# A change to a kernel

A Trainium2 kernel in Tile. Each change is traced through the code before it is run; then its result is given, and at the end why.

## The inputs

From the reference program:

~~~python
kernel_name = 'mk_gnn_preln_d2_gnn_r8_89a80f'
~~~

The reference program's inputs, by name, type and shape:

~~~text
x: float32 [6250, 64]
src: int32 [206250]
dst: int32 [206250]
edge_attr_64: float32 [206250, 64]
edge_weight: float32 [206250]
L0_gnn_W1: float32 [128, 64]
L0_gnn_b1: float32 [64]
L0_gnn_W2: float32 [64, 64]
L0_gnn_b2: float32 [64]
L0_gnn_U1: float32 [128, 64]
L0_gnn_c1: float32 [64]
L0_gnn_U2: float32 [64, 64]
L0_gnn_c2: float32 [64]
~~~

## The kernel

This version passes the check below. Parts that the changes do not touch are left out, as marked.

~~~python
from contextlib import ExitStack
import numpy as np
import concourse.bass as bass
from concourse import mybir
from concourse.masks import make_identity
from concourse._compat import with_exitstack
F32 = mybir.dt.float32
BF16 = mybir.dt.bfloat16
F16 = mybir.dt.float16
I16 = mybir.dt.int16
I32 = mybir.dt.int32
AF = mybir.ActivationFunctionType
ALU = mybir.AluOpType
AX = mybir.AxisListType
PSUM = bass.MemoryType.PSUM
DRAM = bass.MemoryType.DRAM
P = 128
D = 64
W = 64
CT = 16
HC = CT // 2
SC = 4 * CT
# ... lines 23 to 32 stand in the diff
CF = 2
TR = 11
GBUF = 5
FILL = 2
SLICE = 5
HP = 800
GB = (4, 4, 8, 8, 8, 8)
EQ = 231
A_END = 0.84
SINGLE = 3
QC = 4 * BC
UC = 64
# ... lines 45 to 47 left out
class Dims:
    def __init__(self, n, e):
        self.n, self.e = n, e
        self.nb = -(-n // P)
        self.np_ = self.nb * P
        self.t = -(-e // P)
        self.nch = -(-(self.t + 2) // CT)
        self.tp = self.nch * CT
        self.nsc = -(-self.tp // SC)
        self.ep = self.tp * P
        self.nchunk = -(-self.np_ // BC)
        self.out_shape = (2 * D, (self.nchunk + 1) // 2, BC)
        self.banks, b = [], 0
        for k in (4, 2, 1):
            while b + k <= self.nb - (SINGLE if k > 1 else 0):
                self.banks.append((b, k))
# ... lines 64 to 66 left out
        self.bank_of = np.repeat(np.arange(self.nbank), [n for _, n in self.banks])
        self.npair = self.np_ // 2
        c = (np.arange(self.tp) + 0.5) * P * n / e
        self.ws = np.clip(np.round((c - W / 2) / 2) * 2, 0, self.np_ - W).astype(np.int64)
# ... lines 71 to 74 left out
def host_inputs(x, src, dst, edge_attr_64, edge_weight, dm):
# ... lines 76 to 90 left out
    tiles = lambda a: np.ascontiguousarray(a.reshape(dm.tp, P).T)
    runs = lambda a: a.reshape(P, dm.tp)
    return {
# ... lines 94 to 103 left out
        "dst_r": np.ascontiguousarray(np.concatenate([runs(dq), np.append(runs(dq)[1:, 0], dq[-1:])[:, None]], 1)),
# ... lines 105 to 110 left out
def gnn(ctx: ExitStack, tc, dm: Dims, a, out):
    nc = tc.nc
    NB, NPD, TP, NCH, NCK, NPR = dm.nb, dm.np_, dm.tp, dm.nch, dm.nchunk, dm.npair
    BANKS = dm.banks
    NPB = -(-NPR // P)
    NU = NPD // UC
    UPC = BC // UC
    cp = ctx.enter_context(tc.tile_pool(name="cp", bufs=1))
    dr = ctx.enter_context(tc.tile_pool(name="dr", bufs=1, space=DRAM))
    st = ctx.enter_context(tc.tile_pool(name="st", bufs=2))
    ident = cp.tile([P, P], F32, name="ident")
    make_identity(nc, ident)
    iot_i = cp.tile([P, P], I32, name="iot_i")
    nc.gpsimd.iota(iot_i, pattern=[[1, P]], base=0, channel_multiplier=0)
    pb98_i = cp.tile([P, NPB], I32, name="pb98_i")
    nc.gpsimd.iota(pb98_i, pattern=[[2 * NB * P, NPB]], base=0, channel_multiplier=2 * NB)
    cmp_i = cp.tile([P, NB], I32, name="cmp_i")
    nc.gpsimd.iota(cmp_i, pattern=[[P, NB]], base=0, channel_multiplier=1)
    iot = cp.tile([P, P], F32, name="iot")
    ident16 = cp.tile([P, P], F16, name="ident16")
    iot4 = cp.tile([P, P, 4], F16, name="iot4")
    iev4 = cp.tile([P, W // 2, 4], F16, name="iev4")
    ones = cp.tile([P, 1], F32, name="ones")
    nc.gpsimd.memset(ones, 1.0)
    ones16 = cp.tile([P, 1], F16, name="ones16")
    nc.gpsimd.memset(ones16, 1.0)
    pb98 = cp.tile([P, NPB], F32, name="pb98")
# ... lines 138 to 143 stand in the diff
    wb = cp.tile([D + 1, D], F32, name="wb")
# ... lines 145 to 158 stand in the diff
    etab = dr.tile([dm.ep, 3], F32, name="etab")
    JS = NB - SINGLE
    adr = [dr.tile([dm.cols(k) // UC, P, JS, UC], F32, name=f"adr{k}") for k in range(NCK)]
    asd = [dr.tile([P, SINGLE, min(QC, NPD - q)], F32, name=f"asd{q}") for q in range(0, NPD, QC)]
    def gather(to, table, idx):
        nc.gpsimd.indirect_dma_start(
            out=to, out_offset=None, in_=table, in_offset=bass.IndirectOffsetOnAxis(ap=idx, axis=0)
        )
    gp = ctx.enter_context(tc.tile_pool(name="gp", bufs=GBUF))
    ip = ctx.enter_context(tc.tile_pool(name="ip", bufs=2))
    srcs = {}
    def load_src(k):
        if k < dm.nsc:
            srcs[k] = ip.tile([P, SC], I32, tag="src", name="src")
            nc.scalar.dma_start(srcs[k], a["src_c"][k])
    def gathers(c):
        if c == 0:
            load_src(0)
# ... lines 177 to 185 stand in the diff
    for first, end, step in OFFS:
        for c in range(max(8, int(first * NCH)), int(end * NCH) - 1, step):
            lead[c] = min(step, c - offs[-1]) if offs else step
            offs.append(c)
    gs = {c: gathers(c) for c in range(raw)}
    def half(k):
        return slice((k % 2) * D, (k % 2) * D + D)
    def layer_norm(x, k, tag, pool, sq_tag):
        s = st.tile([P, k], F32, tag=f"{tag}s", name=f"{tag}s", bufs=3)
        nc.vector.tensor_reduce(s, x, axis=AX.X, op=ALU.add)
        nc.vector.tensor_scalar(s, s, -1.0 / D, None, op0=ALU.mult)
        nc.vector.tensor_tensor(x, x, s[:, :, None].to_broadcast([P, k, D]), op=ALU.add)
        yield
        sq = pool.tile([P, k, D], F32, tag=sq_tag, name="lnsq")
        nc.scalar.activation(sq, x, AF.Square)
        yield
        ve = st.tile([P, k], F32, tag=f"{tag}ve", name=f"{tag}ve")
        nc.vector.tensor_reduce(ve, sq, axis=AX.X, op=ALU.add)
        nc.vector.tensor_scalar(ve, ve, 1.0 / D, EPS, op0=ALU.mult, op1=ALU.add)
        yield
        sd = st.tile([P, k], F32, tag=f"{tag}sd", name=f"{tag}sd")
        nc.scalar.activation(sd, ve, AF.Sqrt)
        yield
        r = root_end(k, tag, ve, sd)
        nc.vector.scalar_tensor_tensor(
            x, x, 0.0, r[:, :, None].to_broadcast([P, k, D]), op0=ALU.max, op1=ALU.mult
        )
    def root_end(k, tag, ve, sd):
        r = st.tile([P, k], F32, tag=f"{tag}r", name=f"{tag}r")
        nc.vector.reciprocal(r, sd)
        q = st.tile([P, k], F32, tag=f"{tag}q", name=f"{tag}q")
        nc.vector.tensor_tensor(q, r, r, op=ALU.mult)
        nc.vector.tensor_tensor(q, q, ve, op=ALU.mult)
        nc.vector.tensor_scalar(q, q, -0.5, 1.5, op0=ALU.mult, op1=ALU.add)
        nc.vector.tensor_tensor(r, r, q, op=ALU.mult)
        return r
    def rstd_of(mv, k, tag):
        ve = st.tile([P, k], F32, tag=f"{tag}ve", name=f"{tag}ve")
        nc.vector.tensor_scalar(ve, mv[:, :, 1], EPS, None, op0=ALU.add)
        sd = st.tile([P, k], F32, tag=f"{tag}sd", name=f"{tag}sd")
        nc.scalar.activation(sd, ve, AF.Sqrt)
        return lambda: rstd_end(mv, k, tag, ve, sd)
    def rstd_end(mv, k, tag, ve, sd):
        r = root_end(k, tag, ve, sd)
        nm = st.tile([P, k], F32, tag=f"{tag}nm", name=f"{tag}nm")
        nc.vector.scalar_tensor_tensor(nm, mv[:, :, 0], -1.0, r, op0=ALU.mult, op1=ALU.mult)
        return r, nm
    def stats(mv, s, tag):
        bs = st.tile([P, 6], F32, tag=f"{tag}bs", name=f"{tag}bs", bufs=4)
        nc.vector.bn_stats(bs, s)
        nc.vector.bn_aggr(mv, bs)
    def update_loads(k, pool):
        b0, nb = BANKS[k]
        n0, nk = b0 * P, nb * P
        hb = pool.tile([D, BC], F32, tag="hb", name="hb", bufs=1)
        q0, q1 = b0 // 2 * P, -(-(b0 + nb) // 2) * P
        for r in range(2):
            if nb > 1 or b0 % 2 == r:
                nc.sync.dma_start(
                    hb[:, :nk].rearrange("d (q r n) -> d q r n", r=min(2, nb), n=P)[:, :, r if nb > 1 else 0, :],
                    htd[half(r), q0:q1].rearrange("d (q n) -> d q n", n=P),
                )
# ... lines 248 to 259 stand in the diff
            nc.tensor.matmul(
                pn[:, i * D : (i + 1) * D], gt[:, i * P : (i + 1) * P], u2c, start=True, stop=True
            )
        xs = xb[:, :nb, :]
        nc.vector.tensor_tensor(xs, pn[:, : nb * D].rearrange("p (b d) -> p b d", d=D), xs, op=ALU.add)
        mv = st.tile([P, nb, 2], F32, tag="umv", name="umv")
        for i in range(nb):
            stats(mv[:, i, :], xs[:, i, :], "u")
        rs = rstd_of(mv, nb, "u")
        r, nm = rs()
        for i in range(nb):
# ... lines 271 to 277 stand in the diff
        tc.tile_pool(name="pre", bufs=2) as pre,
        tc.tile_pool(name="prep", bufs=2, space=PSUM) as prep,
        tc.manual_schedule(engines={mybir.EngineType.DVE, mybir.EngineType.Activation, mybir.EngineType.PE}),
    ):
        x_nm = pre.tile([P, NB, D], F32, name="x_nm", bufs=1)
        groups = []
        for n in GB + (NB,):
            g0 = groups[-1][1] if groups else 0
            if g0 < NB:
                groups.append((g0, min(NB, g0 + n)))
        w1a, w1b = (cp.tile([P, P], F32, name=n) for n in ("w1a", "w1b"))
        for w in (w1a, w1b):
            nc.vector.memset(w, 0.0)
        warm = st.tile([P, 1], F32, tag="warm", name="warm", bufs=1)
        nc.scalar.activation(warm, ones, AF.Sqrt)
        def load_x(i):
            g0, g1 = groups[i]
            (nc.scalar if i % 2 else nc.sync).dma_start(x_nm[:, g0:g1, :], a["xb"][:, g0:g1, :])
        for i in range(len(groups)):
            load_x(i)
        for h in range(2):
# ... lines 299 to 304 stand in the diff
        nc.scalar.dma_start(wst, a["ws"].to_broadcast([P, TP]))
        for h in range(2):
            nc.sync.dma_start(w1b[half(h), half(h)], a["w1"][D : 2 * D])
        u1a = cp.tile([D, D], F32, name="u1a")
        nc.sync.dma_start(u1a, a["u1"][0:D])
        u1b = cp.tile([D, D], F32, name="u1b")
        nc.sync.dma_start(u1b, a["u1"][D : 2 * D])
        u2c = cp.tile([D + 1, D], F32, name="u2c")
        nc.sync.dma_start(u2c[:D], a["u2"])
        nc.sync.dma_start(u2c[D : D + 1], a["c2"])
        w2t = cp.tile([D, D + 1], F32, name="w2t")
        nc.sync.dma_start(w2t[:, :D], a["w2t"])
        nc.sync.dma_start(w2t[:, D : D + 1], a["b2"])
        c1 = cp.tile([D, 1], F32, name="c1")
# ... lines 319 to 323 left out
        def transpose(k):
            pt = prep.tile([P, BC], F32, tag="pt", name="pt", bufs=3)
            hb = hbs[k] = pre.tile([P, BC], F32, tag="hb", name="hb", bufs=3)
            for i, (b, n) in enumerate(pairs(k)):
                nc.tensor.transpose(
                    pt[: n * D, i * P : (i + 1) * P], x_nm[:, b : b + n, :].rearrange("p b d -> p (b d)"), ident
                )
            for n in (2, 1):
                js = [i for i, q in enumerate(pairs(k)) if q[1] == n]
                if js:
                    to = slice(js[0] * P, (js[-1] + 1) * P)
                    nc.scalar.copy(hb[: n * D, to], pt[: n * D, to])
                    nc.sync.dma_start(htd[: n * D, k * BC + to.start : k * BC + to.stop], hb[: n * D, to])
        def table(k):
            n8 = min(NB, 8 * k + 8) - 8 * k
            hb = hbs.pop(k)
            pp = prep.tile([P, 8, D], F32, tag="pp", name="pp")
            for i, (b, n) in enumerate(pairs(k)):
                nc.tensor.matmul(
                    pp[:, 2 * i : 2 * i + n, :],
                    hb[: n * D, i * P : (i + 1) * P],
                    w1a[: n * D, : n * D],
                    start=True,
                    stop=True,
                )
            tb = pre.tile([P, 8, D], F32, tag="tb", name="tb", bufs=3)
            nc.vector.tensor_tensor(
                tb[:, :n8, :], pp[:, :n8, :], b1b[:, None, :].to_broadcast([P, n8, D]), op=ALU.add
            )
# ... lines 353 to 358 stand in the diff
        for i in range(len(groups) + 3):
            step(i)
            step(i)
            step(i - 1)
            step(i - 1)
            step(i - 2)
# ... lines 365 to 370 left out
        assert kp == NK8
        nc.vector.tensor_copy(iot, iot_i)
        nc.vector.tensor_tensor(dsr16, di, wst, op=ALU.subtract)
        nc.vector.tensor_copy(iot4, iot[:, :, None].to_broadcast([P, P, 4]))
        nc.vector.tensor_scalar(iev4, iot4[:, : W // 2, :], 2.0, None, op0=ALU.mult)
        nc.vector.tensor_copy(ident16, ident)
        nc.vector.tensor_copy(pb98, pb98_i)
        nc.vector.tensor_copy(cmp16, cmp_i[:, :, None].to_broadcast([P, NB, 4]))
# ... lines 379 to 387 stand in the diff
            nc.vector.tensor_reduce(f1, v, axis=AX.X, op=red)
            nc.vector.tensor_scalar(fl[:, j : j + 1], f1, lim, None, op0=op)
        flag(0, dsr16, ALU.min, ALU.is_lt, 0.0)
        flag(1, dsr16, ALU.max, ALU.is_ge, float(W))
    def edge_tables(pool):
        nq = -(-TP // EQ)
        mm = pool.tile([P, 3, nq], F32, tag="mm", name="mm", bufs=1)
        for q in range(nq):
            x0, x1 = q * EQ, min(TP, (q + 1) * EQ)
            n = x1 - x0
            t = pool.tile([P, 8 * EQ + 1], F32, tag="ar", name="et")
# ... lines 399 to 402 left out
            nc.scalar.dma_start(dri, a["dst_r"][:, x0 : x1 + 1])
            nc.scalar.dma_start(sri, a["src_r"][:, x0:x1])
            nc.scalar.dma_start(wri, a["w_r"][:, x0:x1])
            nc.vector.tensor_scalar(hi, sri, 7, None, op0=ALU.arith_shift_right)
            nc.vector.scalar_tensor_tensor(e3[:, :, 1], dri[:, :n], float(NB), hi, op0=ALU.mult, op1=ALU.add)
            nc.vector.tensor_scalar(lo, sri, 127, None, op0=ALU.bitwise_and)
            nc.scalar.copy(e3[:, :, 0], lo)
            nc.vector.tensor_scalar(e3[:, :, 2], wri, WMAX, -WMAX, op0=ALU.min, op1=ALU.max)
            nc.sync.dma_start(etab.rearrange("(p t) c -> p t c", p=P)[:, x0:x1, :], e3)
            nc.vector.tensor_tensor(hi, dri[:, 1:], dri[:, :n], op=ALU.subtract)
            nc.vector.tensor_reduce(mm[:, 0, q : q + 1], hi, axis=AX.X, op=ALU.min)
            nc.vector.tensor_reduce(mm[:, 1, q : q + 1], wri, axis=AX.X, op=ALU.min)
            nc.vector.tensor_reduce(mm[:, 2, q : q + 1], wri, axis=AX.X, op=ALU.max)
        for j, (red, op, lim) in enumerate(
            ((ALU.min, ALU.is_lt, 0.0), (ALU.min, ALU.is_le, -WMAX), (ALU.max, ALU.is_ge, WMAX))
        ):
            f2 = pool.tile([P, 1], F32, tag="f2", name="f2")
            nc.vector.tensor_reduce(f2, mm[:, j, :], axis=AX.X, op=red)
            nc.vector.tensor_scalar(fl[:, 2 + j : 3 + j], f2, lim, None, op0=op)
    def windows(t, starts, unit):
        s, w = int(dm.ws[t]) // unit, W // unit
        res = []
        for k in range(len(starts) - 1):
            x0, x1 = max(s, starts[k]), min(s + w, starts[k + 1])
            if x0 < x1:
                res.append((k, x0 - starts[k], x1 - starts[k], x0 - s))
        return res
    nwin, pwin = {}, {}
    last = {}
    node_starts = [b0 * P for b0, _ in BANKS] + [NPD]
    pair_starts = list(range(0, NPR, BC)) + [NPR]
    for t in range(TP):
        nwin[t] = windows(t, node_starts, 1)
        for k, x0, x1, o in windows(t, pair_starts, 2):
            pwin.setdefault(k, []).append((t, x0, x1, o))
        for k, *_ in nwin[t]:
            last[k] = t
    with ExitStack() as fs:
        pool = lambda n, b, **k: fs.enter_context(tc.tile_pool(name=n, bufs=b, **k))
        ep = pool("ep", 4)
        op = pool("op", 2)
        og = pool("og", 2)
        late = ExitStack()
        ar = late.enter_context(tc.tile_pool(name="ar", bufs=AR))
        pp, lp, sg = (late.enter_context(tc.tile_pool(name=n, bufs=2)) for n in ("ppp", "lp", "sg"))
        psq = pool("psq", 1, space=PSUM)
        psg = pool("psg", 1, space=PSUM)
        psa = pool("psa", 2, space=PSUM)
# ... lines 451 to 469 stand in the diff
            ps = psd.tile([P, BC], F32, tag="pd", name="pr")
            groups = {}
            for t, *rest in pwin[k]:
                groups.setdefault(t // (4 * CT), []).append((t, *rest))
# ... lines 474 to 480 stand in the diff
                    .rearrange("p (q i) -> p q i", i=4)[:, :, None, :]
                    .to_broadcast([P, n // 4, W // 2, 4]),
                    iev4[:, None, :, :].to_broadcast([P, n // 4, W // 2, 4]),
                    op=ALU.is_lt,
                )
                for t, x0, x1, o in ws:
                    j = t - g * 4 * CT
                    nc.tensor.matmul(
                        ps[0:1, x0:x1],
                        ones16,
                        cm[:, j // 4, o : o + x1 - x0, j % 4],
                        start=new,
                        stop=True,
                        skip_group_check=True,
                    )
                    new = False
            bs = pp.tile([1, BC], F32, tag="bs", name="bs", bufs=1)
            nc.sync.dma_start(bs[:, :n_], a["base"][:, BC * k : BC * k + n_])
            nc.vector.tensor_tensor(bs[:, :n_], ps[0:1, :n_], bs[:, :n_], op=ALU.add)
            pc = psw.tile([P, BC], F32, tag="pw", name="pc")
            for i in range(-(-n_ // P)):
                m = min(P, n_ - i * P)
                nc.tensor.matmul(pc[:m, i : i + 1], bs[:, i * P : i * P + m], ones[0:1], start=True, stop=True)
                b = k * BC // P + i
                nc.vector.tensor_scalar(
# ... lines 506 to 511 stand in the diff
            gather(pg[:m].rearrange("p e c -> p (e c)"), etab, rpi[:m, b : b + 1])
            ets[b] = pg
        def pair_block(b):
            m = min(P, NPR - b * P)
            pg = ets[b]
            p16 = pp.tile([P, 4, P], F16, tag="p16", name="p16")
            nc.vector.tensor_copy(p16[:m, 0, :], pg[:m, :, 0])
            nc.vector.tensor_scalar(
                p16[:m, 1, :], pg[:m, :, 1], pb98[:m, b : b + 1], 2000.0, op0=ALU.subtract, op1=ALU.min
            )
            nc.vector.tensor_scalar(p16[:m, 2, :], pg[:m, :, 2], WS, None, op0=ALU.mult)
# ... lines 523 to 530 stand in the diff
                nc.tensor.transpose(pt[:, s, :m], p16[:m, s, :], ident16[:m, :m])
            et = pp.tile([P, 4, P], F16, tag="et", name="et")
            nc.scalar.copy(et[:, :, :m], pt[:, :, :m])
            ets[b] = et
        done_banks = 0
        avail = {}
# ... lines 537 to 546 left out
        def batch(u, h):
# ... lines 548 to 555 left out
            lt = lp.tile([P, 4, P, 4], F16, tag="lt", name="lt")
            nc.vector.tensor_tensor(
                lt,
                iot4[:, None, :, :].to_broadcast([P, 4, P, 4]),
                sl[0].to_broadcast([P, 4, P, 4]),
# ... lines 561 to 563 left out
            hk = lp.tile(hsh, F16, tag="hk", name="hk", bufs=1)
            nc.vector.tensor_tensor(
                hk, iot4[:, None, : 2 * NB, :].to_broadcast(hsh), sl[1].to_broadcast(hsh), op=ALU.is_equal
# ... lines 567 to 572 left out
            for q in range(4):
                fill(FILL)
                ps = psw.tile([P, NB, 8], F32, tag="pw", name="pw")
                for i in range(4):
                    to = ps[:, :, 2 * i : 2 * i + 2].rearrange("p h d -> p d h")
                    for s, w in enumerate(wh):
                        nc.tensor.matmul(
# ... lines 580 to 584 left out
                            skip_group_check=True,
# ... lines 586 to 599 left out
        def direct(u):
# ... lines 601 to 603 left out
            if nj:
# ... lines 605 to 609 left out
                to = outt[half(c), c // 2, ul * UC : (ul + 1) * UC]
# ... lines 611 to 625 left out
        def load(item, v):
            b, parts = item
            j0, nj = BANKS[b]
            for cs in parts:
                t = (tail or ar).tile([P, 4 * UPC, UC], F32, tag="ar", name="ar")
# ... lines 631 to 637 left out
                if b >= dm.single:
                    q, x = divmod(cs[0] * BC, QC)
# ... lines 640 to 642 left out
                if cs is not parts[-1]:
                    yield
        def take_load(it):
            v = {}
            loads.append(load(it, v))
            loaded.append((it, v))
        def dense(item, v):
            b, parts = item
            j0, nj = BANKS[b]
            for p in sorted({c // 2 for cs in parts for c in cs}):
                two = [c for cs in parts for c in cs if c // 2 == p]
                pd = psd.tile([P, BC], F32, tag="pd", name="pd")
                for j in range(nj):
                    for c in two:
                        n = dm.cols(c)
                        nc.tensor.matmul(
                            pd[half(c), :n], h2[:, j0 + j, :], v[c][:, :, j, :], start=j == 0, stop=j == nj - 1
                        )
                    yield
                if len(two) == 2 and dm.cols(two[1]) == BC:
                    to = outt[:, two[0] // 2, :]
                    nc.vector.tensor_tensor(to, pd, to, op=ALU.add)
                else:
                    for c in two:
                        to = outt[half(c), c // 2, : dm.cols(c)]
                        nc.vector.tensor_tensor(to, pd[half(c), : dm.cols(c)], to, op=ALU.add)
        def finish(k, ac):
            nonlocal done_banks
# ... lines 671 to 678 stand in the diff
            for i in range(nb):
                nc.tensor.matmul(pd[half(c), i * P : (i + 1) * P], xb[:, i, :], ident, start=True, stop=True)
            done_banks = k + 1
            if not tail:
                queue.extend((k, c) for c in stored if avail[c] <= k < dm.single)
            to = outt[half(c), c // 2, o : o + nk]
            nc.vector.tensor_tensor(to, pd[half(c), :nk], to, op=ALU.add)
        def raw_rows(gh):
            for _ in layer_norm(gh, HC, "r", ar, "ar"):
                pass
            to = ar.tile([P, HC // 2 * P], F32, tag="ar", name="rawt")
            pt = psw.tile([P, BC], F32, tag="pw", name="pt")
            for i in range(HC // 2):
# ... lines 692 to 698 stand in the diff
        NPK = -(-NPR // BC)
        loads = []
        def tiles_of(c, h):
            n = max(0, min(HC, dm.t - c * CT - h * HC))
            return n, (n - OFF if c in offs and h == 1 else n)
        def load_ea(c, h):
            if c < NCH:
                n = HC // 2 * P
                eas[c, h] = ep.tile([P, n], F32, tag="ea", name="ea")
                i = nc.sync.dma_start(eas[c, h], a["ea_t"][c, :, h * n : (h + 1) * n]).ins
                with tc.issue_after(i):
                    some_loads((TL + h) // 2 if tail else 1)
        def q_products(c, h):
            n, ng = tiles_of(c, h)
            if not n:
# ... lines 714 to 763 stand in the diff
                    )
        k32s = {}
        def load_keys(c):
            n = OFF * P
            e0 = ((c + 1) * CT - OFF) * P
            k32s[c] = og.tile([P, n], I32, tag="k32", name="k32", bufs=1)
            nc.sync.dma_start(
                k32s[c], a["src_r"].rearrange("p t -> (p t)")[None, e0 : e0 + n].to_broadcast([P, n])
            )
        def product_gather(c):
            n = OFF * P
            k32 = k32s.pop(c)
            k16 = og.tile([P, n], I16, tag="k16", name="k16", bufs=1)
            nc.scalar.copy(k16, k32)
            kq = k16.rearrange("p (q i) -> p q i", i=4)[:, None, :, :]
            ps = psg.tile([P, n], F32, tag="pg", name="pgt")
            parts = list(range(0, NB, HG))
            for q, b0 in enumerate(parts):
                m = min(HG, NB - b0)
                sh = [P, m, n // 4, 4]
                o = og.tile([P, HG, n // 4, 4], F16, tag="ohg", name="ohg")
                if (q + 1) * NACT // len(parts) > q * NACT // len(parts):
                    sq = og.tile([P, HG, n], BF16, tag="sq", name="sq", bufs=1)
                    for i in range(m):
                        nc.scalar.activation(sq[:, i, :], k16, AF.Square, bias=cneg[:, b0 + i : b0 + i + 1])
                    nc.scalar.activation(
                        o[:, :m].rearrange("p m q i -> p m (q i)"), sq[:, :m, :], AF.Relu, bias=ones, scale=-1.0
                    )
                else:
                    nc.vector.tensor_tensor(
                        o[:, :m], kq.to_broadcast(sh), cmp16[:, b0 : b0 + m, None, :].to_broadcast(sh), op=ALU.is_equal
                    )
                for i in range(m):
                    nc.tensor.matmul(
                        ps,
                        tab16[:, b0 + i].rearrange("p s d -> p (s d)"),
# ... lines 800 to 804 left out
            g = og.tile([P, n], F32, tag="gtt", name="gtt", bufs=1)
# ... lines 806 to 852 left out
        fin = set()
        load_ea(0, 0)
        load_ea(0, 1)
        for c in range(NCH):
            units = list(range(upto[c - 1] if c else 0, upto[c]))
            if c >= raw:
                gs[c] = gathers(c)
            with tc.high_priority(offset=HP):
# ... lines 861 to 866 left out
                for k in sorted(acc):
                    assert len(acc) <= 2
                    if last[k] < (c + 1) * CT or c == NCH - 1:
                        finish(k, acc.pop(k))
# ... lines 871 to 874 left out
            if c == 0:
                edge_tables(ar)
# ... lines 877 to 879 left out
            for u in units:
                if u % 4 == 0:
                    pair_block(u // 4)
                batch(u, 0)
                batch(u, 1)
                store(u)
                fill(100)
                fills.append(direct(u))
            while gathered < min(NPB, 4 * min(c + 1, NPK)) and 4 * (gathered - 1) <= upto[c]:
# ... lines 889 to 895 stand in the diff
                    pace = -(-NPS // lead[o])
            advance_products(pace)
            for o in offs:
                if c + 1 + lead[o] == o:
                    load_keys(o)
            for h in range(2):
                load_ea(c + 1, h)
            for k in range(len(BANKS)):
                if k >= done_banks and k not in fin and last[k] < (c + 2) * CT and len(uloads) < 2:
                    uloads[k] = update_loads(k, op)
                    fin.add(k)
# ... lines 907 to 923 left out
    with ExitStack() as ss:
        sp = ss.enter_context(tc.tile_pool(name="sp", bufs=1))
        psg = ss.enter_context(tc.tile_pool(name="psg", bufs=2, space=PSUM))
        pss = ss.enter_context(tc.tile_pool(name="pss", bufs=2, space=PSUM))
        f1 = sp.tile([P, 1], F32, name="f1")
        nc.vector.tensor_reduce(f1, fl, axis=AX.X, op=ALU.add)
# ... lines 930 to 936 stand in the diff
            bas_i = sp.tile([P, NB], I32, name="bas_i")
            nc.gpsimd.iota(bas_i, pattern=[[P, NB]], base=0, channel_multiplier=0)
            bas = sp.tile([P, NB], F32, name="bas")
            nc.vector.tensor_copy(bas, bas_i)
            dst_i = sp.tile([P, TP], I32, name="dst_i")
            nc.sync.dma_start(dst_i, a["dst_t"])
            w_f = sp.tile([P, TP], F32, name="w_f")
            nc.sync.dma_start(w_f, a["w_t"])
            src_i = sp.tile([P, dm.nsc, SC], I32, name="src_i")
            nc.sync.dma_start(src_i, a["src_c"].rearrange("s p t -> p s t"))
            src_i = src_i.rearrange("p s t -> p (s t)")
            def one(first, cols, i, ea):
                r = sp.tile([P, D + 1], F32, tag="r", name="r")
                nc.vector.memset(r[:, D : D + 1], 1.0)
                g = sp.tile([P, D], F32, tag="sg", name="sg")
                gather(g, tab if first else tab2, cols["ic"][:, i : i + 1])
                if first:
                    pq = pss.tile([P, BC], F32, tag="pd", name="pq")
# ... lines 955 to 961 stand in the diff
                db = sp.tile([P, NB], F32, tag="db", name="db")
                nc.vector.tensor_tensor(db, cols["dc"][:, i : i + 1].to_broadcast([P, NB]), bas, op=ALU.subtract)
                for b0 in range(0, NB, BG):
                    b1 = min(NB, b0 + BG)
                    oh = sp.tile([P, BG, P], F32, tag="soh", name="soh", bufs=2)
                    nc.vector.tensor_tensor(
                        oh[:, : b1 - b0],
                        db[:, b0:b1, None].to_broadcast([P, b1 - b0, P]),
                        iot[:, None, :].to_broadcast([P, b1 - b0, P]),
# ... lines 971 to 973 left out
                    for b in range(b0, b1):
                        nc.tensor.matmul(pg[:, b - b0, :], oh[:, b - b0, :], r, start=True, stop=True)
                    nc.vector.tensor_tensor(agg[:, b0:b1, :], pg[:, : b1 - b0, :], agg[:, b0:b1, :], op=ALU.add)
            def slow(first):
                nc.vector.memset(agg, 0.0)
                with tc.For_i(0, TP, CT) as t0:
                    ea = None
                    if first:
                        ea = sp.tile([P, HC * P], F32, tag="sea", name="sea")
                        nc.sync.dma_start(ea, a["ea_t"].rearrange("c f e -> (c f) e")[bass.ds(t0 * (P // CT), P), :])
                    cols = {}
                    for nm, dt, v in (("ic", I32, src_i), ("dc", F32, dst_i), ("wc", F32, w_f)):
                        cols[nm] = sp.tile([P, CT], dt, tag=nm, name=nm)
                        nc.vector.tensor_copy(cols[nm], v[:, bass.ds(t0, CT)])
                    for i in range(CT):
                        one(first, cols, i, ea)
                for k, (b0, nb) in enumerate(BANKS):
                    n0, nk = b0 * P, nb * P
                    hb, xb = update_loads(k, sp)
                    if not first:
                        nc.sync.dma_start(
                            xb[:, :nb, :], xtab[n0 : n0 + nk, :].rearrange("(b p) d -> p b d", p=P)
                        )
                        ab = agg[:, b0 : b0 + nb, :D]
                        nc.vector.tensor_tensor(ab, ab, xb[:, :nb, :], op=ALU.add)
                    pt = psg.tile([P, BC], F32, tag="pg", name="pt")
                    for i in range(nb):
                        nc.tensor.transpose(pt[: D + 1, i * P : (i + 1) * P], agg[:, b0 + i, :], ident)
# ... lines 1002 to 1008 stand in the diff
            slow(True)
            slow(False)
def arrays_of(inputs, dm):
    f = lambda k: np.ascontiguousarray(inputs[k])
    arrays = host_inputs(f("x"), f("src"), f("dst"), f("edge_attr_64"), f("edge_weight"), dm)
    arrays["w1"] = f("L0_gnn_W1")
    arrays["w2t"] = np.ascontiguousarray(f("L0_gnn_W2").T)
# ... lines 1016 to 1022 left out
def nodes_of(o, dm):
    o = o.reshape(2, D, -1, BC).transpose(2, 0, 3, 1).reshape(-1, D)
# ... lines 1025 to 1031 left out
    dm = Dims(n, inputs["src"].shape[0])
# ... lines 1033 to 1043 left out
~~~

## The check

Each version is built for the chip and then run in the instruction-level simulator with its race detector on. The run must end, and the outputs must be finite and agree with the reference within bounds. A version can fail by a data race, a semaphore race, a deadlock, NaN or inf, wrong values, a read of memory that it has not written, or a refusal by the build. The simulator fills memory that was never written with NaN and refuses most reads of bytes that still belong to an earlier tile. Tile gives a tile its slot at its first write; tiles of one tag take their slots in the order in which the code first writes them, while other ready work may be reordered; a deadlock over slots is found when the kernel is built. The race detector takes semaphore waits and drains, with what follows from them, as order. Queue order serves between TensorE's matmuls and transposes, except in the row-tile case below; on another engine it does not order a compute instruction's write after an earlier compute instruction's read, whatever the distance. It also counts as data races, when nothing orders them, two engines on one PSUM bank and 32-partition quadrant, reads included; two matmuls from different row tiles of one tiling mode into one bank and quadrant; and two Pool instructions in which different Q7 cores both read or both write the same 16 partitions, the cores being counted from each operand's start partition. A wait on an engine's compute instruction covers its earlier compute instructions. Most reads of SBUF or PSUM bytes last written under another tensor's name are refused, padding included.

## Change 1, to the kernel above

~~~diff
--- before.py
+++ after.py
@@ -23,10 +23,14 @@
 RAW = 3
 BC = 512
 HG = 3
+LOV = 0
+RTS = 3
 OFF = 4
 OFFS = ((0.12, 1.0, 6),)
 NACT = 5
-PMAX = 60000.0
+RS = 2.0**7
+RMAX = 60000.0
+HI = 1.0 - 2.0**-11
 AR = 4
 TL = 4
 LAG = 5
@@ -138,6 +142,12 @@
     cmp16 = cp.tile([P, NB, 4], I16, name="cmp16")
     cneg = cp.tile([P, NB], F32, name="cneg")
     two_i = cp.tile([P, D], F32, name="two_i")
+    minus16 = cp.tile([P, P], F16, name="minus16")
+    onesr = cp.tile([1, P], F32, name="onesr")
+    nc.gpsimd.memset(onesr, 1.0)
+    degs = cp.tile([P, NPB, 3], F32, name="degs")
+    wb2 = cp.tile([P, D], F32, name="wb2")
+    bub = cp.tile([P, D], F32, name="bub")
     dsr16 = cp.tile([P, TP], F16, name="dsr16")
     outt = cp.tile([P, (NCK + 1) // 2, BC], F32, name="outt")
     h2 = cp.tile([P, NB, D], F32, name="h2")
@@ -145,14 +155,11 @@
     gt = cp.tile([D + 1, BC], F32, name="gt")
     nc.gpsimd.memset(gt[D : D + 1], 1.0)
     bad_i = cp.tile([1, 1], I32, name="bad_i")
-    fl = cp.tile([P, 9 + NPB], F32, name="fl")
+    fl = cp.tile([P, 6 + NPB + len(BANKS)], F32, name="fl")
     nc.gpsimd.memset(fl, 0.0)
-    rts = []
-    for j in range(3):
-        r = cp.tile([P, HC, D + 1], F32, name=f"rt{j}")
-        nc.gpsimd.memset(r[:, :, D : D + 1], 1.0)
-        rts.append(r)
+    rts = [cp.tile([P, HC, 2, D], F16, name=f"rt{j}") for j in range(RTS)]
     tab = dr.tile([NPD, D], F32, name="tab")
+    tabs = dr.tile([NPD, 2 * D], F16, name="tabs")
     tab2 = dr.tile([NPD, D], F32, name="tab2")
     xtab = dr.tile([NPD, D], F32, name="xtab")
     htd = dr.tile([P, -(-NB // 2) * P], F32, name="htd")
@@ -177,9 +184,11 @@
         if c * CT % SC == CT:
             load_src(c * CT // SC + 1)
         g = gp.tile([P, CT, D], F32, tag="g", name="g")
+        if c >= raw:
+            g = g.bitcast(F16)
         for i in range(min(CT - OFF if c in offs else CT, dm.t - c * CT)):
             t = c * CT + i
-            gather(g[:, i, :], a["x"] if c < raw else tab, srcs[t // SC][:, t % SC : t % SC + 1])
+            gather(g[:, i, :], a["x"] if c < raw else tabs, srcs[t // SC][:, t % SC : t % SC + 1])
         return g
     raw = min(RAW, dm.t // CT)
     offs, lead = [], {}
@@ -248,12 +257,27 @@
         xb = pool.tile([P, 4, D], F32, tag="xb", name="xb")
         nc.sync.dma_start(xb[:, :nb, :], a["xb"][:, b0 : b0 + nb, :])
         return hb, xb
-    def update(k, aggt, hb, xb, psp, slow=False):
+    def update(k, aggt, hb, xb, psp, fast=True):
         b0, nb = BANKS[k]
         n0, nk = b0 * P, nb * P
         ps = psp.tile([P, BC], F32, tag="pd", name="pu")
-        nc.tensor.matmul(ps[:D, :nk], wb, aggt, start=True, stop=False)
-        nc.tensor.matmul(ps[:D, :nk], u1a, hb[:, :nk], start=False, stop=True)
+        nc.tensor.matmul(ps[:D, :nk], wb2 if fast else wb, aggt, start=True, stop=False, skip_group_check=True)
+        for b in range(b0 // 2, (b0 + nb + 1) // 2) if fast else ():
+            p0, p1 = max(0, n0 // 2 - b * P), min(P, (n0 + nk) // 2 - b * P)
+            to = ps[:D, :nk].rearrange("f (p d) -> f p d", d=2)
+            q = b * P + p0 - n0 // 2
+            for d in range(2):
+                db = st.tile([P, D], F32, tag="db", name="db")
+                nc.scalar.activation(db[p0:p1], bub[p0:p1], AF.Copy, scale=degs[p0:p1, b, 1 + d : 2 + d])
+                nc.tensor.matmul(
+                    to[:, q : q + p1 - p0, d],
+                    db[p0:p1],
+                    ident[p0:p1, p0:p1],
+                    start=False,
+                    stop=False,
+                    skip_group_check=True,
+                )
+        nc.tensor.matmul(ps[:D, :nk], u1a, hb[:, :nk], start=False, stop=True, skip_group_check=True)
         nc.scalar.activation(gt[:D, :nk], ps[:D, :nk], AF.Relu, bias=c1)
         pn = psp.tile([P, BC], F32, tag="pd", name="pn")
         for i in range(nb):
@@ -271,7 +295,7 @@
             nc.scalar.activation(
                 h2[:, b0 + i, :], xs[:, i, :], AF.Relu, bias=nm[:, i : i + 1], scale=r[:, i : i + 1]
             )
-        if slow:
+        if not fast:
             for to, v in ((tab2, h2[:, b0 : b0 + nb, :]), (xtab, xs)):
                 nc.sync.dma_start(to[n0 : n0 + nk, :].rearrange("(b p) d -> p b d", p=P), v)
     with (
@@ -299,6 +323,7 @@
             nc.sync.dma_start(w1a[half(h), half(h)], a["w1"][0:D])
         b1b = cp.tile([P, D], F32, name="b1b")
         nc.sync.dma_start(b1b, a["b1"].to_broadcast([P, D]))
+        b1r = cp.tile([1, HC, D], F32, name="b1r")
         di = pre.tile([P, TP], I32, name="di", bufs=1)
         nc.scalar.dma_start(di, a["dst_t"])
         wst = pre.tile([P, TP], F32, name="wst", bufs=1)
@@ -353,6 +378,15 @@
             nc.sync.dma_start(
                 tab[8 * k * P : (8 * k + n8) * P, :].rearrange("(b p) d -> p b d", p=P), tb[:, :n8, :]
             )
+            t2 = pre.tile([P, 8, 2, D], F16, tag="t2", name="t2", bufs=3)
+            nc.scalar.activation(t2[:, :n8, 0, :], tb[:, :n8, :], AF.Copy, scale=RS)
+            nc.vector.scalar_tensor_tensor(
+                t2[:, :n8, 1, :], tb[:, :n8, :], RS, t2[:, :n8, 0, :], op0=ALU.mult, op1=ALU.subtract
+            )
+            nc.sync.dma_start(
+                tabs[8 * k * P : (8 * k + n8) * P, :].rearrange("(b p) d -> p b d", p=P),
+                t2[:, :n8].rearrange("p b s d -> p b (s d)"),
+            )
         lns = [layer_norm(x_nm[:, g0:g1, :], g1 - g0, f"l{i}", pre, "lnsq") for i, (g0, g1) in enumerate(groups)]
         step = lambda i: next(lns[i], None) if 0 <= i < len(lns) else None
         kt = kp = 0
@@ -379,9 +413,17 @@
         nc.vector.tensor_scalar(cneg, cmp_i, -1.0, None, op0=ALU.mult)
         for h in range(2):
             nc.vector.tensor_copy(two_i[half(h), :], ident[half(h), half(h)])
-        psw = prep.tile([D + 1, D], F32, name="psw", bufs=1)
-        nc.tensor.matmul(psw, w2t, u1b, start=True, stop=True)
-        nc.vector.tensor_copy(wb, psw)
+        nc.vector.tensor_scalar(minus16, ident, -1.0, None, op0=ALU.mult)
+        nc.vector.tensor_scalar(w1b, w1b, RS, None, op0=ALU.mult)
+        nc.vector.tensor_scalar(b1r, b1b[0:1, None, :].to_broadcast([1, HC, D]), RS, None, op0=ALU.mult)
+        psw = prep.tile([P, 3, D], F32, name="psw", bufs=1)
+        nc.tensor.matmul(psw[: D + 1, 0, :], w2t, u1b, start=True, stop=True)
+        nc.vector.tensor_copy(wb, psw[: D + 1, 0, :])
+        for h in range(2):
+            nc.tensor.matmul(psw[half(h), 1, :], w2t[:, :D], u1b, start=True, stop=True)
+        nc.vector.tensor_scalar(wb2, psw[:, 1, :], 1 / RS, None, op0=ALU.mult)
+        nc.tensor.matmul(psw[:, 2, :], w2t[:, D : D + 1].to_broadcast([D, P]), u1b, start=True, stop=True)
+        nc.vector.tensor_copy(bub, psw[:, 2, :])
         nc.vector.memset(outt, 0.0)
         f1 = pre.tile([P, 1], F32, name="f1", bufs=1)
         def flag(j, v, red, op, lim):
@@ -451,19 +493,19 @@
         psw = pool("psw", 2, space=PSUM)
         psd = pool("psd", 2, space=PSUM)
         tab16 = og.tile([P, NB, 2, D], F16, name="tab16", bufs=1)
-        def split_table():
-            for q, b0 in enumerate(range(0, NB, 32)):
+        def load_table():
+            for b0 in range(0, NB, 32):
                 n = min(32, NB - b0)
-                t = ar.tile([P, 32, D], F32, tag="ar", name="tbl")[:, :n, :]
-                nc.sync.dma_start(t, tab[b0 * P : (b0 + n) * P, :].rearrange("(b p) d -> p b d", p=P))
-                for j, (red, op, lim) in enumerate(((ALU.min, ALU.is_le, -PMAX), (ALU.max, ALU.is_ge, PMAX))):
-                    f1 = og.tile([P, 1], F32, tag="f1", name="f1")
-                    nc.vector.tensor_reduce(f1, t, axis=AX.XY, op=red)
-                    nc.vector.tensor_scalar(fl[:, 5 + 2 * q + j : 6 + 2 * q + j], f1, lim, None, op0=op)
-                nc.vector.tensor_scalar(t, t, PMAX, -PMAX, op0=ALU.min, op1=ALU.max)
-                t16 = tab16[:, b0 : b0 + n]
-                nc.scalar.copy(t16[:, :, 0, :], t)
-                nc.vector.tensor_tensor(t16[:, :, 1, :], t, t16[:, :, 0, :], op=ALU.subtract)
+                t16 = tab16[:, b0 : b0 + n].rearrange("p b s d -> p b (s d)")
+                nc.sync.dma_start(t16, tabs[b0 * P : (b0 + n) * P, :].rearrange("(b p) d -> p b d", p=P))
+                yield
+        def table_range():
+            t = ar.tile([P, 32 * D], F32, tag="ar", name="sqs").bitcast(BF16)
+            f1 = og.tile([P, 1], F32, tag="f1", name="f1")
+            nc.scalar.activation(
+                t[:, : NB * D].rearrange("p (b d) -> p b d", d=D), tab16[:, :, 0, :], AF.Square, accum_out=f1
+            )
+            nc.vector.tensor_scalar(fl[:, 5:6], f1, RMAX * RMAX, None, op0=ALU.is_gt)
         rpi = cp.tile([P, NPB], I32, name="rpi")
         def row_starts(k):
             n_ = min(BC, NPR - BC * k)
@@ -474,7 +516,8 @@
             new = True
             for g, ws in groups.items():
                 n = min(4 * CT, TP - g * 4 * CT)
-                cm = op.tile([P, CT, W // 2, 4], F16, tag="oh", name="cm")
+                cm = ar.tile([P, 32 * D], F32, tag="ar", name="cm").bitcast(F16)
+                cm = cm.rearrange("p (q w i) -> p q w i", w=W // 2, i=4)
                 nc.vector.tensor_tensor(
                     cm[:, : n // 4],
                     dsr16[:, g * 4 * CT : g * 4 * CT + n]
@@ -506,6 +549,7 @@
                     rpi[:m, b : b + 1], pc[:m, i : i + 1], float(dm.ep - P), 0.0, op0=ALU.min, op1=ALU.max
                 )
         ets = {}
+        degrees = set()
         def pair_gather(b):
             m = min(P, NPR - b * P)
             pg = pp.tile([P, P, 3], F32, tag="pg", name="pg")
@@ -523,8 +567,21 @@
             nc.vector.scalar_tensor_tensor(
                 p16[:m, 3, :], pg[:m, :, 2], WS, p16[:m, 2, :], op0=ALU.mult, op1=ALU.subtract
             )
+            kc = pp.tile([P, P], F16, tag="kc", name="kc")
+            for d in range(2):
+                nc.vector.tensor_scalar(
+                    kc[:m],
+                    p16[:m, 1, :],
+                    float(NB * (2 - d)),
+                    None,
+                    op0=ALU.is_lt,
+                    op1=ALU.add,
+                    accum_out=degs[:m, b, d : d + 1],
+                )
+            nc.vector.tensor_tensor(degs[:m, b, 2:3], degs[:m, b, 0:1], degs[:m, b, 1:2], op=ALU.subtract)
+            degrees.add(b)
             nc.vector.tensor_scalar(
-                fl[:m, 9 + b : 10 + b], p16[:m, 1, P - 1 : P], float(2 * NB), None, op0=ALU.is_lt
+                fl[:m, 6 + b : 7 + b], p16[:m, 1, P - 1 : P], float(2 * NB), None, op0=ALU.is_lt
             )
             pt = psw.tile([P, 4, P], F16, tag="pw", name="pt16")
             for s in range(4):
@@ -671,8 +728,17 @@
             b0, nb = BANKS[k]
             nk = nb * P
             hb, xb = uloads.pop(k)
-            ag = op.tile([D + 1, BC], F32, tag="ag", name="ag", bufs=1)
-            nc.scalar.copy(ag[:, :nk], ac[: D + 1, :nk])
+            assert all(b in degrees for b in range(b0 // 2, (b0 + nb + 1) // 2))
+            ag = op.tile([P, BC], F32, tag="ag", name="ag", bufs=1)
+            nc.scalar.copy(ag[:, :nk], ac[:, :nk])
+            ok = op.tile([P, BC], BF16, tag="ok", name="ok", bufs=1)
+            fn = st.tile([P, 1], F32, tag="fn", name="fn")
+            nc.vector.tensor_scalar(
+                ok[:, :nk], ag[:, :nk], RMAX, None, op0=ALU.is_le, op1=ALU.add, accum_out=fn
+            )
+            nc.vector.tensor_scalar(
+                fl[:, 6 + NPB + k : 7 + NPB + k], fn, float(nk), None, op0=ALU.is_lt
+            )
             update(k, ag[:, :nk], hb, xb, psd)
             c, o = divmod(b0 * P, BC)
             pd = psd.tile([P, BC], F32, tag="pd", name="pd")
@@ -692,7 +758,7 @@
                 nc.tensor.transpose(
                     pt[:, i * P : (i + 1) * P], gh[:, 2 * i : 2 * i + 2, :].rearrange("p t d -> p (t d)"), ident
                 )
-            nc.scalar.copy(to, pt)
+            nc.scalar.activation(to, pt, AF.Copy, scale=RS)
             return to
         gtt = {}
         acc, uloads, eas, ohs, pqs = {}, {}, {}, {}, {}
@@ -714,50 +780,65 @@
                 return
             while ng < n and c not in gtt:
                 advance_products(1)
-            rt_ = raw_rows(gs[c][:, h * HC : h * HC + n, :]) if c < raw else None
+            gh = gs[c][:, h * HC : h * HC + n] if c < raw else gs[c][:, h * HC : h * HC + ng]
+            rt_ = raw_rows(gh) if c < raw else None
             pq = pqs[c, h] = psq.tile([P, HC, D], F32, tag="pq", name="pq")
+            def mm(to, l, r_, start=False):
+                nc.tensor.matmul(to, l, r_, start=start, stop=True, skip_group_check=True)
             for i in range(-(-n // 2)):
-                to = pq[:, 2 * i : 2 * i + 2, :]
-                nc.tensor.matmul(to, eas[c, h][:, i * P : (i + 1) * P], w1b, start=True, stop=c >= raw, skip_group_check=2 * i >= ng)
+                mm(pq[:, 2 * i : 2 * i + 2, :], eas[c, h][:, i * P : (i + 1) * P], w1b, True)
                 if c < raw:
-                    nc.tensor.matmul(to, rt_[:, i * P : (i + 1) * P], w1a, start=False, stop=True)
+                    mm(pq[:, 2 * i : 2 * i + 2, :], rt_[:, i * P : (i + 1) * P], w1a)
                 for j in range(2 * i, 2 * i + 2) if 2 * i >= ng else ():
                     o = (j - ng) * P
-                    nc.tensor.matmul(pq[:, j, :], gtt[c][:, o : o + P], two_i, start=False, stop=True, skip_group_check=True)
+                    mm(pq[:, j, :], gtt[c][:, o : o + P], two_i)
+            if c < raw:
+                mm(pq[:, :n, :], onesr, b1r[:, :n, :])
+            else:
+                for s in range(2):
+                    mm(pq[:, :ng, :], ident16, gh[:, :, s * D : (s + 1) * D])
         def messages(c, h):
             n, ng = tiles_of(c, h)
             if not n:
                 return
-            gh = gs[c][:, h * HC : h * HC + n, :]
             pq = pqs.pop((c, h))
             r = rts[(2 * c + h) % len(rts)]
-            add = b1b[:, None, :].to_broadcast([P, n, D]) if c < raw else gh[:, :ng]
-            nc.vector.tensor_tensor(gh[:, :ng], pq[:, :ng], add, op=ALU.add)
-            nc.scalar.activation(r[:, :ng, :D], gh[:, :ng], AF.Relu)
-            if ng < n:
-                nc.scalar.activation(r[:, ng:n, :D], pq[:, ng:n], AF.Relu)
+            if LOV and (2 * c + h) % LOV == 0:
+                nc.scalar.activation(r[:, :n, 0, :], pq[:, :n], AF.Relu)
+                nc.vector.scalar_tensor_tensor(
+                    r[:, :n, 1, :], pq[:, :n], 0.0, r[:, :n, 0, :], op0=ALU.max, op1=ALU.subtract
+                )
+            else:
+                nc.scalar.activation(r[:, :n, 0, :], pq[:, :n], AF.Relu, scale=HI)
+                nc.tensor.matmul(
+                    pq[:, :n], minus16, r[:, :n, 0, :], start=False, stop=True, skip_group_check=True
+                )
+                nc.scalar.activation(r[:, :n, 1, :], pq[:, :n], AF.Relu)
         def one_hots(c):
-            nt = min(CT, dm.t - c * CT)
-            ohs[c] = op.tile([P, CT, W], F32, tag="oh", name="oh")
+            nq = -(-min(CT, dm.t - c * CT) // 4)
+            ohs[c] = op.tile([P, CT // 4, W, 4], F16, tag="oh", name="oh")
+            sh = [P, nq, W, 4]
             nc.vector.tensor_tensor(
-                ohs[c][:, :nt],
-                dsr16[:, c * CT : c * CT + nt, None].to_broadcast([P, nt, W]),
-                iot[:, None, :W].to_broadcast([P, nt, W]),
+                ohs[c][:, :nq],
+                dsr16[:, c * CT : c * CT + 4 * nq]
+                .rearrange("p (q i) -> p q i", i=4)[:, :, None, :]
+                .to_broadcast(sh),
+                iot4[:, None, :W, :].to_broadcast(sh),
                 op=ALU.is_equal,
             )
         def sums(c, h):
             n, _ = tiles_of(c, h)
             r = rts[(2 * c + h) % len(rts)]
             for i in range(n):
-                t = c * CT + h * HC + i
-                for k, x0, x1, o in nwin[t]:
+                j = h * HC + i
+                for k, x0, x1, o in nwin[c * CT + j]:
                     new = k not in acc
                     if new:
                         acc[k] = psa.tile([P, BC], F32, tag="acc", name="acc")
                     nc.tensor.matmul(
-                        acc[k][: D + 1, x0:x1],
-                        r[:, i, :],
-                        ohs[c][:, h * HC + i, o : o + x1 - x0],
+                        acc[k][:, x0:x1],
+                        r[:, i].rearrange("p s d -> p (s d)"),
+                        ohs[c][:, j // 4, o : o + x1 - x0, j % 4],
                         start=new,
                         stop=True,
                         skip_group_check=True,
@@ -889,7 +970,9 @@
                 pair_gather(gathered)
                 gathered += 1
             if offs and c == max(0, offs[0] - lead[offs[0]] - 3):
-                split_table()
+                for _ in load_table():
+                    pass
+                table_range()
             for o in offs:
                 if c + lead[o] == o:
                     pgs.append(product_gather(o))
@@ -930,7 +1013,7 @@
         pb = pss.tile([P, BC], F32, tag="pd", name="pb")
         nc.tensor.matmul(pb[0:1, 0:1], f1, ones, start=True, stop=True)
         nc.vector.tensor_copy(bad_i, pb[0:1, 0:1])
-        bad = nc.values_load(bad_i[0:1, 0:1], min_val=0, max_val=P * (9 + NPB))
+        bad = nc.values_load(bad_i[0:1, 0:1], min_val=0, max_val=P * (6 + NPB + len(BANKS)))
         with tc.If(bad != 0):
             agg = sp.tile([P, NB, D + 1], F32, name="agg")
             BG = 7
@@ -955,7 +1038,7 @@
                     nc.tensor.matmul(
                         pq[:, :D], ea[half(i), i // 2 * P : i // 2 * P + P], w1b[half(i), half(i)], start=True, stop=True
                     )
-                    nc.vector.tensor_tensor(g, pq[:, :D], g, op=ALU.add)
+                    nc.vector.scalar_tensor_tensor(g, pq[:, :D], 1 / RS, g, op0=ALU.mult, op1=ALU.add)
                     nc.scalar.activation(r[:, :D], g, AF.Relu)
                 else:
                     nc.vector.tensor_tensor(r[:, :D], g, cols["wc"][:, i : i + 1].to_broadcast([P, D]), op=ALU.mult)
@@ -1002,7 +1085,7 @@
                     ag = sp.tile([D + 1, BC], F32, tag="sag", name="sag")
                     nc.vector.tensor_copy(ag[:, :nk], pt[: D + 1, :nk])
                     if first:
-                        update(k, ag[:, :nk], hb, xb, pss, slow=True)
+                        update(k, ag[:, :nk], hb, xb, pss, fast=False)
                     else:
                         k_, o = divmod(n0, BC)
                         nc.sync.dma_start(out[half(k_), k_ // 2, o : o + nk], ag[:D, :nk])
~~~

### Trace

1. Hunks in order.
 - Constants: RS = 128, RMAX and HI come in.
 - cp tiles: minus16, onesr, degs, wb2 and bub are added, fl is resized, and rts become F16 [P, HC, 2, D].
 - DRAM: tabs [NPD, 2D] F16. Chunks from raw on gather from it into g bitcast to F16.
 - update: wb2 with K=128, new db matmuls into PSUM `ps`, then u1a.
 - Setup: b1r is added, and t2 is written to tabs.
 - `w1b` is scaled in place, and psw grows to three slices.
 - load_table and table_range replace split_table; cm moves to tag "ar".
 - pair_block fills degs by accum_out.
 - finish copies 128 rows and adds a flag per bank.
 - raw_rows scales by RS. q_products, messages, one_hots and sums are rewritten.
 - Slow path: 1/RS, and `fast=False`.

2. fl layout. Columns 0 to 4 are unchanged, 5 is the table range, 6+b the pairs, and 6+NPB+k the banks. The width 6+NPB+len(BANKS) fits, and the memset covers columns that are never flagged.

3. Table split. `t2[:, :n8, 0, :]` is f16(128·tb), and slice 1 is 128·tb minus it. A row has 128 f16 = 256 bytes. `g.bitcast(F16)` turns [P,16,64] F32 into [P,16,128] F16, so `gather(g[:, i, :], tabs, ...)` matches in size. The source is written before the raw chunks end, under the name tabs. Scales agree: w1b, b1r and the raw rows are all multiplied by RS, and wb2 by 1/RS.

4. Degrees. The key is dst·NB + hi − 2·NB·pair. d=0 counts keys below 2·NB, and d=1 counts keys below NB, the even node. degs column 2 is the difference, the odd node. `scale=degs[p0:p1, b, 1 + d : 2 + d]` pairs these with `to[..., d]`. finish asserts that the blocks are in `degrees`. The counts are consistent.

5. cm. A 32·64 F32 slot bitcast to F16 has 4096 elements, so q = 32 while only n//4 ≤ 16 are used. It fits.

6. one_hots covers 4·nq tiles; dsr16 has TP columns, a multiple of 16, so the last trip stays in range.

7. update, full banks. With b0 = 0, nb = 4: b runs over 0 and 1; for b=0, p0=0, p1=128, q=0, and for b=1, p0=0, p1=128, q=128. Every db matmul has K=128. wb2 has K=128 and starts the bank, so its bits are set over nk columns, and the rest accumulate. u1a has K=64 on rows 0–63. No two K=64 row tiles meet here.

8. update, single banks. Do the row tiles stay equal there? The BANKS loop takes fours and twos up to nb − 3, so the singles begin at an even b0 and number three or four. The second single always has odd b0 = 2m+1. There `range(b0 // 2, (b0 + nb + 1) // 2)` gives b = m; p0 = (2m+1)·64 − 128m = 64, and p1 = 128. So `db[p0:p1]` and `ident[p0:p1, p0:p1]` lie on partitions 64–127: K=64, M=64, row position 64.

9. The next PE instruction on that bank is `nc.tensor.matmul(ps[:D, :nk], u1a, hb[:, :nk], start=False, ...)`, with u1a and hb on partitions 0–63: K=64, M=64, row position 0. Both write ps partitions 0–63, the same columns, bank and quadrants, from different row tiles of one 64-row mode.

10. Does anything order them? hb was loaded by update_loads beforehand, so u1a waits on a DMA at most; no reader of ps stands between. Both are TensorE writes. The Trainium skill, in its PSUM page, states that different row tiles may not access one bank at once and that software must synchronise them; two such writes raise a collision or give wrong sums. Tile gives queue order only between TensorE instructions, which is not enough across row tiles. The old update used wb (K=65) and u1a, both from row 0, so the pair is new. The finding stands: an unordered pair on one bank, on every run that finishes the odd single bank.

11. q_products. pq is [P, 8, 64] F32 = 2048 bytes, one bank. The loop has `mm(pq[:, 2 * i : 2 * i + 2, :], eas..., w1b, True)` for every i. The Trainium skill's PSUM page says that a first_mm write clears the written bits over the whole 2 KiB bank in its quadrants. Trip i=0 sets columns 0–127; i=1 clears them and sets 128–255; after i=3 only 384–511 are set. The raw w1a matmul directly after each start still adds properly.

12. After the loop, `mm(pq[:, :n, :], onesr, b1r[:, :n, :])` uses start=False over all columns. Columns 0–383 have clear bits, so b1 overwrites edge product plus row product; only the last pair adds. For c ≥ raw, the first ident16 matmul likewise overwrites pairs 0–2, losing the edge product; the second slice adds.

13. Does the simulator clear the whole bank? sums uses `start=new` once per acc bank, and later windows in fresh columns rely on cleared bits, so yes. The old code added the gathered rows on VectorE or accumulated straight after each start, so it was unaffected. In offloaded halves, `two_i` lands inside the loop and is correct, but minus16 later overwrites pairs whose bits were cleared. The messages are therefore wrong yet finite, and no flag tests for that.

14. messages otherwise: r0 = f16(HI·relu), minus16 subtracts it, and Relu gives the remainder; negatives stay zero. PE, ACT and PE alternate on pq with dependencies that Tile tracks.

15. The other new operands look legal: F16 with F16 and F32 with F32 in each matmul. onesr with K=1 meets only K=128 writes in pq, a different tiling mode. psw's halves differ in column tile, not in row tile.

16. Weighing: two faults, neither dependent on the schedule. The missing edge products show only in the output comparison. The row-tile conflict in update is met by the race detector during the run, at the odd single bank. A data race is expected to be reported first, with wrong values the close second.

Verdict before the run: it fails with a data race (chance of passing: 3 in 100).

### Result

The version failed with a data race.

~~~text
PsumBankConflict: PSUM bank conflict (core 0): PE WRITE(pu_27191) and the earlier PE WRITE(pu_27191) both use PSUM bank 6, partitions 0-31, and nothing orders them: the earlier instruction is PE instruction #25666 and engine PE is only synchronized with PE instructions through #25661. PSUM collision: two Tensor Engine matmuls from different row tiles (stationary operands at SBUF partitions 64 and 0, tiling mode 64x64) write the same PSUM bank quadrant (partitions 0-63 and 0-63) without ordering. The PE array runs different row tiles of one tiling mode concurrently; on trn2 this is NRT error 1004 (PSUM_COLLISION) at 4 or more fp32 columns per matmul and silently wrong sums at 1-2 columns.
Prior Instruction I-27198 :  PE Matmult out=[dt.float32@pu_27191_set+1:[[512, 64], [2, 64]]] in=[dt.float32@ident_63_set+8256:[[128, 64], [1, 64]], dt.float32@db_27196_set+4096:[[64, 64], [1, 64]]] start_tensor_calc=False stop_tensor_calc=False tile_size=(64, 64) tile_position=(64, 0)  update:S[PE_49]++1
Current Instruction I-27199 :  PE Matmult wait:S[DMAHW4_49]>=1312 out=[dt.float32@pu_27191_set:[[512, 64], [1, 128]]] in=[dt.float32@hb_27086_set:[[512, 64], [1, 128]], dt.float32@u1a_317_set:[[64, 64], [1, 64]]] start_tensor_calc=False stop_tensor_calc=True tile_size=(64, 64) tile_position=(0, 0)  update:S[PE_49]++1
~~~

## Trying a fix

Steps 8 to 10 found it: I-27198 is the `ident`/`db` matmul from row 64 and I-27199 is `u1a` from row 0, both into `pu_27191`. A repair must give the `db` matmuls all 128 rows. Steps 11 and 12 name a second fault, also mended: one start per `pq` bank.

~~~diff
--- before.py
+++ after.py
@@ -147,4 +147,5 @@
     nc.gpsimd.memset(onesr, 1.0)
     degs = cp.tile([P, NPB, 3], F32, name="degs")
+    nc.gpsimd.memset(degs, 0.0)
     wb2 = cp.tile([P, D], F32, name="wb2")
     bub = cp.tile([P, D], F32, name="bub")
@@ -269,9 +270,9 @@
             for d in range(2):
                 db = st.tile([P, D], F32, tag="db", name="db")
-                nc.scalar.activation(db[p0:p1], bub[p0:p1], AF.Copy, scale=degs[p0:p1, b, 1 + d : 2 + d])
+                nc.scalar.activation(db, bub, AF.Copy, scale=degs[:, b, 1 + d : 2 + d])
                 nc.tensor.matmul(
                     to[:, q : q + p1 - p0, d],
-                    db[p0:p1],
-                    ident[p0:p1, p0:p1],
+                    db,
+                    ident[:, p0:p1],
                     start=False,
                     stop=False,
@@ -787,5 +788,5 @@
                 nc.tensor.matmul(to, l, r_, start=start, stop=True, skip_group_check=True)
             for i in range(-(-n // 2)):
-                mm(pq[:, 2 * i : 2 * i + 2, :], eas[c, h][:, i * P : (i + 1) * P], w1b, True)
+                mm(pq[:, 2 * i : 2 * i + 2, :], eas[c, h][:, i * P : (i + 1) * P], w1b, i == 0)
                 if c < raw:
                     mm(pq[:, 2 * i : 2 * i + 2, :], rt_[:, i * P : (i + 1) * P], w1a)
~~~

With K=128 every `db` matmul spans all rows, as the full banks already do, and `ident[:, p0:p1]` picks the same pairs. The memset keeps rows missing from a short last block finite. In `pq` only the first pair clears bits, so later pairs overwrite once and then accumulate. No tile grows beyond its slot. What remains is a fault that the early stop hid, in the f16 accuracy or in the later tail. Chance of passing: 85 in 100.

The patched version passed the check.

The patched version passed; it was not run on a chip. The run shows no conflict left in `update` and outputs within bounds. The `degs` memset and the `i == 0` start were not tested alone, so neither is proven. The patch cures the fault without added waits between matmuls: every `db` matmul now has K=128. It gives up only the 64-row contraction in single banks, where half the rows meet zeros. The text before the patch says that a repair must use all 128 rows, which is too strict: an order between the two matmuls, or operands on one row tile, would also meet the rule.

## Why change 1 failed

The deciding rule is in the message and in the Trainium skill's PSUM page: different row tiles may not access one bank at the same time, and software must order them. Before the change the K=65 `wb` matmul and `u1a` both started at row 0.

The second fault's rule is in the same page: a start clears the written bits of the whole bank in the quadrants written, so a later accumulating matmul overwrites the earlier pairs. The old code added the gathered rows on VectorE or accumulated directly after a start.

A chip would be harmed: the page gives error 1004 at four or more fp32 columns for such row-tile pairs, and the two matmuls write 64 and 128.

The trace in hindsight. Steps 8 to 10 decided it, and they hold. Step 8's count of three or four singles from an even b0 holds for every graph of at least three blocks, because the loops for k=4 and k=2 stop at `self.nb - SINGLE`. The second fault, of steps 11 to 13, was mended in the patched version with `i == 0`. The first run stopped before it could show and no run had it alone, so its effect rests on the code and the rule.

To carry over. When added matmuls slice the contraction by partition range, work out the start partition of each for odd and single blocks, and check that no two matmuls that write the same PSUM bank and quadrant from different row tiles of one tiling mode are left unordered; queue order does not count there.
